# A change to a kernel

A Trainium2 kernel in raw Bass for eight cores. Each change is traced through the code before it is run; then its result is given, and at the end why.

## The inputs

From the reference program:

~~~python
kernel_name = 'mk_recurrent_d1_jaxref_2048_30f04d'
~~~

The reference program's inputs, by name, type and shape, before any split over the cores:

~~~text
L0_attn_x: float32 [8, 2048, 2048]
L0_attn_Wq: float32 [2048, 2048]
L0_attn_Wk: float32 [512, 2048]
L0_attn_Wv: float32 [512, 2048]
L0_attn_Wo: float32 [2048, 2048]
L0_attn_q_norm_w: float32 [128]
L0_attn_k_norm_w: float32 [128]
L0_attn_Wrq: float32 [384, 2048]
L0_attn_Wrk: float32 [384, 2048]
L0_attn_graph_scale: float32 [12]
L0_ffn_gate_w: float32 [5632, 2048]
L0_ffn_up_w: float32 [5632, 2048]
L0_ffn_down_w: float32 [2048, 5632]
L0_ffn_gate_s: float32 [5632]
L0_ffn_up_s: float32 [5632]
L0_ffn_down_s: float32 [2048]
~~~

## The kernel

This version passes the check below. Parts that the changes do not touch are left out, as marked.

~~~python
import numpy as np
import ml_dtypes
from contextlib import ExitStack
import concourse.bass as bass
import concourse.mybir as mybir
from concourse.bass_utils import run_bass_kernel_spmd
F32 = mybir.dt.float32
BF16 = mybir.dt.bfloat16
AF = mybir.ActivationFunctionType
ALU = mybir.AluOpType
AX = mybir.AxisListType
S = 2048
E = 2048
NH = 16
NKV = 4
NGH = 12
INTER = 5632
NIC = INTER // 128
NEC = E // 128
NTT = S // 128
NG = 4
EPS_LN = 1e-5
EPS_RMS = 1e-6
INV_SQRT_D = float(1.0 / np.sqrt(128.0))
BMARGIN2 = 0.012
KB = 1024
NSLOT = 6
PIECE = 2048
P_K, P_Q, P_R, P_F = 0, 4, 20, 26
P_O = P_F + 2 * 132
N_PIECE = P_O + 64
NKU = 16
NQK = 32
NUNIT = NQK + 12
NGO = 8
NXW = 8
AHEAD = 5
NQUAD = 16 * (1 + 2 + 3 + 4)
def _ap(h, off, dims):
    return bass.AP(h, off, dims)
def quads_before(g, h):
    return 16 * sum(gg + 1 for gg in range(g)) + h * (g + 1)
def fill_range(g, q):
    if g == 0:
        return 0, 0
    n = 16 * (g + 1)
    return 64 * q // n, 64 * (q + 1) // n
def fill_tile(g, q):
    a, b = fill_range(g, q)
    return 16 * (g - 1) + b // 4 - 1 if b > a and b % 4 == 0 else None
def build_program():
    nc = bass.Bass("TRN2", target_bir_lowering=False)
    def dram(name, shape, dt, kind="ExternalInput"):
        return nc.dram_tensor(name, shape, dt, kind=kind)
    x_h = dram("x", [S, E], F32)
    wv_h = dram("wv", [4, 128, PIECE], F32)
    wk_h = dram("wk", [NKV, 128, PIECE], F32)
    wq_h = dram("wq", [NH, 128, PIECE], F32)
    wr_h = dram("wr", [6, 128, PIECE], F32)
    wg_h = dram("wg", [NIC, 128, PIECE], F32)
    wu_h = dram("wu", [NIC, 128, PIECE], F32)
    wd_h = dram("wd", [NIC, 128, PIECE], F32)
    wo_h = dram("wo", [16, 128, PIECE], F32)
    qnw_h = dram("qnw", [128, 1], F32)
    knw_h = dram("knw", [128, 1], F32)
# ... lines 66 to 77 left out
    y_h = dram("y", [S, E], F32, "ExternalOutput")
    spk_h = dram("sp_k", [NKV, 128, S], BF16, "Internal")
    spv_h = dram("sp_v", [128, NTT * 512], BF16, "Internal")
    sprk_h = dram("sp_rk", [3, 128, S], BF16, "Internal")
    sprq_h = dram("sp_rq", [3, 128, S], BF16, "Internal")
    sprqu_h = dram("sp_rqu", [128, S], BF16, "Internal")
    sprks_h = dram("sp_rks", [128, S], BF16, "Internal")
    spq_h = dram("sp_q", [NG, NH, 128, 512], BF16, "Internal")
    spg_h = dram("sp_g", [S, E], BF16, "Internal")
    bst_h = dram("b_st", [4, 6], F32, "Internal")
    with ExitStack() as L0:
        sbuf = lambda n, sh, dt: L0.enter_context(nc.sbuf_tensor(n, sh, dt))
        sem = lambda n: L0.enter_context(nc.semaphore(n))
        ident = sbuf("c_ident", [128, 128], BF16)
        rtm = sbuf("c_rtm", [128, 128], BF16)
        onesm = sbuf("c_ones", [128, 128], BF16)
# ... lines 94 to 117 left out
        at = lambda n, kb, sh, dt: nc.alloc_sbuf_tensor_at(n, sh, dt, offset=abase + kb * KB)
# ... lines 119 to 136 left out
        ut2 = at("ut2", 200, [128, 1024], F32)
        wvs = at("wvs", 176, [128, 4 * PIECE], BF16)
        uout = at("uout", 192, [128, 4 * 1024], BF16)
        rout = at("rout", 96, [128, 4 * 1024], BF16)
        kfm = at("kfm", 0, [128, NKV * S], BF16)
        vsb = at("vsb", 16, [128, NTT * 512], BF16)
        rkn = at("rkn", 32, [128, 8 * 512], BF16)
        rks = at("rks", 40, [128, 4 * 1024], BF16)
        qg = [at("qg0", 56, [128, 8 * 512], BF16), at("qg1", 88, [128, 8 * 512], BF16)]
        rqn = [at("rqn0", 48, [128, 8 * 512], BF16), at("rqn1", 96, [128, 8 * 512], BF16)]
        rqs = [at("rqs0", 180, [128, 4 * 512], BF16), at("rqs1", 104, [128, 4 * 512], BF16)]
        pt = at("pt", 108, [128, 3 * 2048], BF16)
        ob = at("ob", 120, [128, 2 * NH * 512], BF16)
        ssb = at("ssb", 152, [128, 2 * 512], F32)
        rcp = at("rcp", 156, [128, 2 * 512], F32)
        wtmp = at("wtmp", 160, [128, 2 * 512], F32)
        xw = at("xw", 164, [128, NXW * 512], F32)
        gw = at("gw", 184, [128, NXW * 512], BF16)
        with ExitStack() as PA:
            tp = PA.enter_context(nc.psum_tensor("tp", [128, E], BF16))
            vps = PA.enter_context(nc.psum_tensor("vps", [128, 2 * 512], F32))
            kps = PA.enter_context(nc.psum_tensor("kps", [128, 2 * 512], F32))
            ksm = PA.enter_context(nc.psum_tensor("k_sum", [128, 512], F32))
            krt = PA.enter_context(nc.psum_tensor("k_rot", [128, 512], F32))
        with ExitStack() as PB:
            ups = PB.enter_context(nc.psum_tensor("u_ps", [128, 2 * 1024], F32))
            sps = PB.enter_context(nc.psum_tensor("u_sum", [128, 1024], F32))
            rps = PB.enter_context(nc.psum_tensor("u_rot", [128, 1024], F32))
        with ExitStack() as PC:
            fps = PC.enter_context(nc.psum_tensor("f_ps", [128, 4096], F32))
        with ExitStack() as PD:
            dps = PD.enter_context(nc.psum_tensor("d_ps", [128, 4096], F32))
        with ExitStack() as PE_:
            sc = PE_.enter_context(nc.psum_tensor("sc", [128, 4 * 512], F32))
            ops = PE_.enter_context(nc.psum_tensor("o_ps", [128, 2 * 512], F32))
            sms = PE_.enter_context(nc.psum_tensor("sm_ps", [128, 512], F32))
            wps = PE_.enter_context(nc.psum_tensor("w_ps", [128, 512], F32))
        with ExitStack() as PF:
            fin = PF.enter_context(nc.psum_tensor("fin", [128, 4096], F32))
# ... lines 176 to 179 left out
        vM = sem("vM"); vE = sem("vE"); vS = [sem(f"vS{i}") for i in range(4)]
        kM = sem("kM"); kSq = sem("kSq"); kSm = sem("kSm"); kLn = sem("kLn"); kRs = sem("kRs")
        kH = sem("kH"); kR = sem("kR"); kT = sem("kT"); kN = sem("kN"); kNS = sem("kNS")
        kX = sem("kX"); kO = sem("kO")
        uM = sem("uM"); uSq = sem("uSq"); uSm = sem("uSm"); uLn = sem("uLn"); uRs = sem("uRs")
        uH = sem("uH"); uR = sem("uR"); uT = sem("uT"); uN = sem("uN"); uNS = sem("uNS")
        uX = sem("uX"); uO = sem("uO"); uS = [sem(f"uS{i}") for i in range(4)]
        rS = [sem(f"rS{i}") for i in range(2)]
        bA = sem("bA"); bO = sem("bO"); bL = sem("bL"); bN = sem("bN"); bD = sem("bD")
        bP = sem("bP"); bB = sem("bB")
        fG = sem("fG"); fU = sem("fU"); fSi = sem("fSi"); fH = sem("fH")
        fD = sem("fD"); dT = sem("dT"); dV = sem("dV"); gE = sem("gE")
        gS = [sem(f"gS{i}") for i in range(NGO)]
        kL = sem("kL"); qL = [sem("qL0"), sem("qL1")]; rL = [sem("rL0"), sem("rL1")]
        eC = sem("eC"); eEx = sem("eEx"); eTr = sem("eTr"); eQ = sem("eQ")
        eSc = sem("eSc"); eRc = sem("eRc"); eNo = sem("eNo")
        oW = sem("oW"); oT = sem("oT"); oV = sem("oV"); oY = sem("oY")
        wL = [sem(f"wL{i}") for i in range(NXW)]; yS = [sem(f"yS{i}") for i in range(NXW)]
        def ring_ap(i, a, n):
            o = (i % NSLOT) * PIECE + a
            return ring[:, o:o + n]
        def piece_loaded(eng, i):
            eng.wait_ge(ringL[i % NSLOT], 16 * (i // NSLOT + 1))
        def piece_source(i):
            if i < P_Q:
                return wk_h, i - P_K
            if i < P_R:
                return wq_h, i - P_Q
            if i < P_F:
                return wr_h, i - P_R
            if i < P_O:
                j = (i - P_F) % 132
                if j >= 88:
                    return wd_h, j - 88
                return (wg_h, wu_h)[j % 2], j // 2
            return wo_h, (i - P_O) % 16
        def piece_used(eng, i):
            if i < P_Q:
                eng.wait_ge(kM, NKU - 4 + i + 1)
            elif i < P_F:
                eng.wait_ge(uM, 2 * (i - P_Q + 1))
            elif i < P_O:
                half, j = (i - P_F) // 132, (i - P_F) % 132
                if j < 88:
                    eng.wait_ge((fG, fU)[j % 2], NIC * half + j // 2 + 1)
                else:
                    p, b = half * 4 + (j - 88) // 11, (j - 88) % 11
                    if b < 10:
                        eng.wait_ge(fD, 10 * p + b + 1)
                    else:
                        eng.wait_ge(dT, 8 * (p + 1))
            else:
                ge, hq = (i - P_O) // 4, (i - P_O) % 4
                if hq == 3:
                    eng.wait_ge(oT, 4 * (ge + 1))
                elif ge < 12:
                    eng.wait_ge(oW, 3 * (4 * ge + 3) + hq + 1)
                else:
                    eng.wait_ge(oW, 12 * ge + 4 * hq + 4)
        def unit(u):
            if u < NQK:
                return "q", u // 2, u % 2
            return "r", (u - NQK) // 2, u % 2
        def kv_of(h):
            return h // 4
        def load_q(eng, g, half):
            eng.dma_start(
                out=qg[half][:, :],
                in_=_ap(spq_h, (g * NH + 8 * half) * 128 * 512,
                        [[512, 128], [128 * 512, 8], [1, 512]]),
            ).then_inc(qL[half], 16)
        def load_rq(eng, g):
            b = g % 2
            for r in range(4):
                for oc in (1, 2):
                    eng.dma_start(
                        out=rqn[b][32 * r:32 * r + 32, (oc - 1) * 2048:oc * 2048],
                        in_=_ap(sprq_h, oc * 128 * S + g * 512,
                                [[S, 32], [32 * S, 4], [1, 512]]),
                    ).then_inc(rL[b], 16)
            for a in range(2):
                for k, src in enumerate((sprq_h, sprks_h)):
                    eng.dma_start(
                        out=rqs[b][64 * a + 32 * k:64 * a + 32 * k + 32, :],
                        in_=_ap(src, g * 512, [[S, 32], [32 * S, 4], [1, 512]]),
                    ).then_inc(rL[b], 16)
        with nc.Block("main") as block:
            @block.gpsimd
            def _(gpsimd):
                for i in range(4):
                    gpsimd.dma_start(
                        out=wvs[:, i * PIECE:(i + 1) * PIECE],
                        in_=_ap(wv_h, i * 128 * PIECE, [[PIECE, 128], [1, PIECE]]),
                    ).then_inc(wvL[i], 16)
                for i in range(N_PIECE):
                    if i < NSLOT:
                        gpsimd.wait_ge(aX, (2, 3, 4, 5, 8, 10)[i])
                    if i >= NSLOT:
                        piece_used(gpsimd, i - NSLOT)
                    src, j = piece_source(i)
                    gpsimd.dma_start(
                        out=ring_ap(i, 0, PIECE),
                        in_=_ap(src, j * 128 * PIECE, [[PIECE, 128], [1, PIECE]]),
                    ).then_inc(ringL[i % NSLOT], 16)
            @block.sync
            def _(sync):
                def load_x(t):
                    sync.dma_start(
                        out=xt[:, (t % 4) * E:(t % 4 + 1) * E],
                        in_=_ap(x_h, t * 128 * E, [[E, 128], [1, E]]),
                    ).then_inc(xL[t % 4], 16)
                def store_v(t):
                    sync.wait_ge(vE, t + 1)
                    sync.dma_start(
                        out=_ap(spv_h, t * 512, [[NTT * 512, 128], [1, 512]]),
                        in_=vst[:, (t % 4) * 512:(t % 4 + 1) * 512],
                    ).then_inc(vS[t % 4], 16)
                def store_k(n):
                    oc, qd = n % 4, n // 4
                    sync.wait_ge(kO, n + 1)
                    sync.dma_start(
                        out=_ap(spk_h, oc * 128 * S + qd * 512, [[S, 128], [1, 512]]),
                        in_=uout[:, (n % 4) * 1024:(n % 4) * 1024 + 512],
                    ).then_inc(uS[n % 4], 16)
                def load_angles(qd):
                    for dst, src in ((cosf, cosf_h), (sinf, sinf_h)):
                        sync.dma_start(out=dst[:, qd * 512:(qd + 1) * 512],
                                       in_=_ap(src, qd * 512, [[S, 128], [1, 512]])
                                       ).then_inc(csL, 16)
# ... lines 309 to 366 left out
                def store_g(n):
                    hh, e, t = n // 32, n // 8 % 4, n % 8
                    sync.wait_ge(gE, n + 1)
                    sync.dma_start(
                        out=_ap(spg_h, (hh * 8 + t) * 128 * E + e * 512, [[E, 128], [1, 512]]),
                        in_=gout[:, (n % NGO) * 512:(n % NGO + 1) * 512],
                    ).then_inc(gS[n % NGO], 16)
                for n in range(64):
                    store_g(n)
                sync.wait_ge(dT, 64)
                load_q(sync, 0, 1)
                load_rq(sync, 1)
                def load_w(i):
                    e, t = i // 4 % 4, i // 16 * 4 + i % 4
                    s = i % NXW
                    if i >= NXW:
                        sync.wait_ge(yS[s], 16 * (i // NXW))
                    sync.dma_start(
                        out=xw[:, s * 512:(s + 1) * 512],
                        in_=_ap(x_h, t * 128 * E + e * 512, [[E, 128], [1, 512]]),
                    ).then_inc(wL[s], 16)
                    sync.dma_start(
                        out=gw[:, s * 512:(s + 1) * 512],
                        in_=_ap(spg_h, t * 128 * E + e * 512, [[E, 128], [1, 512]]),
                    ).then_inc(wL[s], 16)
                def store_y(i):
                    e, t = i // 4 % 4, i // 16 * 4 + i % 4
                    s = i % NXW
                    sync.wait_ge(oY, i + 1)
                    sync.dma_start(
                        out=_ap(y_h, t * 128 * E + e * 512, [[E, 128], [1, 512]]),
                        in_=xw[:, s * 512:(s + 1) * 512],
                    ).then_inc(yS[s], 16)
                    if i + AHEAD < 64:
                        load_w(i + AHEAD)
                for i in range(NGO):
                    sync.wait_ge(gS[i], 16 * (64 // NGO))
                for i in range(AHEAD):
                    load_w(i)
                for g in range(NG):
                    for q in range(16 * (g + 1)):
                        if q == 0 and g >= 1:
                            sync.wait_ge(eQ, quads_before(g, 0))
                            load_q(sync, g, 1)
                            if g + 1 < NG:
                                load_rq(sync, g + 1)
                        if q == 8 * (g + 1) and g + 1 < NG:
                            sync.wait_ge(eQ, quads_before(g, 8))
                            load_q(sync, g + 1, 0)
                        i = fill_tile(g, q)
                        if i is not None:
                            store_y(i)
                for i in range(48, 64):
                    store_y(i)
                for i in range(NXW):
                    sync.wait_ge(yS[i], 16 * (64 // NXW))
            @block.tensor
            def _(tensor):
                tensor.wait_ge(iI, 16)
                def transposes(t):
                    tensor.wait_ge(aX, t + 1)
                    for hf in range(2):
                        if t >= 1:
                            tensor.wait_ge(aE, 2 * (t - 1) + hf + 1)
                        for j in range(8 * hf, 8 * hf + 8):
                            mm = tensor.transpose(
                                tp[:, j * 128:(j + 1) * 128],
                                xnt[:, (t % 2) * E + j * 128:(t % 2) * E + (j + 1) * 128],
                                ident[:, :])
                        mm.then_inc(aT, 1)
# ... lines 437 to 449 left out
                def k_sums(n):
                    po = (n % 2) * 1024
                    tensor.wait_ge(kSq, n + 1)
                    if n >= 1:
                        tensor.wait_ge(kLn, n)
                    tensor.matmul(ksm[:, :], onesm[:, :], usq[:, po:po + 512],
                                  start=True, stop=True).then_inc(kSm, 1)
                def k_rot(n):
                    po = (n % 2) * 1024
                    tensor.wait_ge(kH, n + 1)
                    if n >= 1:
                        tensor.wait_ge(kX, n)
                    tensor.matmul(krt[:, :], rtm[:, :], uhat[:, po:po + 512],
                                  start=True, stop=True).then_inc(kR, 1)
                def k_nsum(n):
                    po = (n % 2) * 1024
                    tensor.wait_ge(kN, n + 1)
                    tensor.wait_ge(kT, n + 1)
                    tensor.matmul(krt[:, :], onesm[:, :], usq2[:, po:po + 512],
                                  start=True, stop=True).then_inc(kNS, 1)
# ... lines 470 to 579 left out
                for half in range(2):
# ... lines 581 to 603 left out
                    for e in range(4):
                        p = half * 4 + e
                        for b in range(11):
                            pc = fb + 88 + e * 11 + b
                            piece_loaded(tensor, pc)
                            if e == 0:
                                tensor.wait_ge(fH, NIC * half + 4 * b + 4)
                            for t in range(8):
                                if b == 0:
                                    if e == 0:
                                        tensor.wait_ge((fSi, fH)[t // 2 % 2],
                                                       NIC * half + 43 + t // 4)
                                    else:
                                        tensor.wait_ge(dV, 8 * (p - 1) + t + 1)
                                for i in range(4):
                                    ic = 4 * b + i
                                    mm = tensor.matmul(
                                        dps[:, t * 512:(t + 1) * 512],
                                        hfm[:, ic * 1024 + t * 128:ic * 1024 + (t + 1) * 128],
                                        ring_ap(pc, i * 512, 512),
                                        start=(ic == 0), stop=(ic == NIC - 1))
                                if b == 10:
                                    mm.then_inc(dT, 1)
                            if b < 10:
                                mm.then_inc(fD, 1)
                def scores(g, h, i, k):
                    kv = kv_of(h)
                    cols = [128 * c if i == g else 0 for c in range(4)]
                    outs = []
                    for c in range(4):
                        o0 = c * 512 + (cols[c] if c % 2 == 0 else 0)
                        outs.append(sc[:, o0:o0 + 512 - cols[c]])
                    for a in range(2):
                        if k == 0:
                            tensor.wait_ge(dV, 56 + 2 * a + 2)
                        else:
                            tensor.wait_ge(eEx, 2 * (k - 1) + a + 1)
                    if h < 4:
                        for c in range(4):
                            a = c % 2
                            kc = h * 1024 + (2 * i + c // 2) * 128
                            tensor.matmul(
                                outs[c], rks[64 * a:64 * a + 64, kc:kc + 128],
                                rqs[g % 2][64 * a:64 * a + 64,
                                           h * 512 + cols[c]:(h + 1) * 512],
                                start=True, stop=False)
                    elif h < NGH:
                        for c in range(4):
                            kc = (h - 4) * 512 + i * 128
                            tensor.matmul(
                                outs[c], rkn[32 * c:32 * c + 32, kc:kc + 128],
                                rqn[g % 2][32 * c:32 * c + 32,
                                           (h - 4) * 512 + cols[c]:(h - 3) * 512],
                                start=True, stop=False)
                    for c in range(4):
                        j = 4 * i + c
                        mm = tensor.matmul(
                            outs[c],
                            kfm[:, kv * S + j * 128:kv * S + (j + 1) * 128],
                            qg[h // 8][:, h % 8 * 512 + cols[c]:(h % 8 + 1) * 512],
                            start=(h >= NGH), stop=True)
                        if c % 2 == 1:
                            mm.then_inc(eC, 1)
                def weighted_values(g, h, i, k):
                    x = 16 * g + h
                    kv = kv_of(h)
                    slot = (k % 3) * 2048
                    for which in range(2):
                        if i == 0 and which == 0:
                            if x < 2:
                                tensor.wait_ge(dV, 56 + 4 + x + 1)
                            else:
                                tensor.wait_ge(eNo, x - 1)
                        if i == 0 and which == 1:
                            if x == 0:
                                tensor.wait_ge(dV, 63)
                            else:
                                tensor.wait_ge(eSc, x)
                        for c in range(4):
                            if which == 0 and c % 2 == 0:
                                if i == g:
                                    tensor.wait_ge(eTr, 2 * x + c // 2 + 1)
                                else:
                                    tensor.wait_ge(eEx, 2 * k + c // 2 + 1)
                            n0 = 128 * c if i == g else 0
                            off = slot + ((0, 512, 1024, 1280)[c] if i == g else 512 * c)
                            j = 4 * i + c
                            mm = tensor.matmul(
                                ops[:, (x % 2) * 512 + n0:(x % 2 + 1) * 512]
                                if which == 0 else sms[:, n0:512],
                                vsb[:, j * 512 + kv * 128:j * 512 + (kv + 1) * 128]
                                if which == 0 else onesm[:, :],
                                pt[:, off:off + 512 - n0],
                                start=(j == 0), stop=(j == 4 * g + 3))
                    mm.then_inc(eQ, 1)
                def project(g, e, t, hq, out):
                    if t == 0:
                        piece_loaded(tensor, P_O + 16 * g + e * 4 + hq)
                    if e == 0 and t == 0:
                        tensor.wait_ge(eNo, 16 * g + 4 * hq + 4)
                    for hi in range(4):
                        h = 4 * hq + hi
                        lo = (g % 2) * NH * 512 + h * 512 + t * 128
                        mm = tensor.matmul(
                            out, ob[:, lo:lo + 128],
                            ring_ap(P_O + 16 * g + e * 4 + hq, hi * 512, 512),
                            start=(h == 0), stop=(h == NH - 1))
                    mm.then_inc(oT if hq == 3 else oW, 1)
                tensor.wait_ge(kL, 16 * 50)
                pending = None
                k = 0
                for g in range(NG):
                    tensor.wait_ge(rL[g % 2], 16 * 12 * (g // 2 + 1))
                    for h in range(NH):
                        if h % 8 == 0:
                            tensor.wait_ge(qL[h // 8], 16 * (g + 1))
                        for i in range(g + 1):
                            scores(g, h, i, k)
                            if pending is not None:
                                weighted_values(*pending)
                            pending = (g, h, i, k)
                            k += 1
                            for w in range(*fill_range(g, h * (g + 1) + i)):
                                n = 16 * (g - 1) + w // 4
                                if w % 4 == 0:
                                    if n == 0:
                                        tensor.wait_ge(dV, 64)
                                    else:
                                        tensor.wait_ge(oV, n)
                                project(g - 1, w // 16, w // 4 % 4, w % 4, wps[:, :])
                weighted_values(*pending)
                for e in range(4):
                    for hq in range(4):
                        for t in range(4):
                            if hq == 0:
                                if e == 0 and t % 2 == 0:
                                    tensor.wait_ge(eEx, 2 * (NQUAD - 1) + t // 2 + 1)
                                elif e == 1 and t < 2:
                                    tensor.wait_ge(eNo, 63 + t)
                                elif e == 1:
                                    tensor.wait_ge((eSc, oV)[t - 2], (64, 48)[t - 2])
                                elif e >= 2:
                                    tensor.wait_ge(oV, 48 + 4 * (e - 2) + t + 1)
                            bank = 4 * (e % 2) + t
                            project(3, e, t, hq, fin[:, bank * 512:(bank + 1) * 512])
            @block.scalar
            def _(scalar):
                scalar.wait_ge(cst, 1)
                def evac_v(t):
                    scalar.wait_ge(vM, t + 1)
                    if t >= 4:
                        scalar.wait_ge(vS[t % 4], 16 * (t // 4))
                    scalar.copy(vst[:, (t % 4) * 512:(t % 4 + 1) * 512],
                                vps[:, (t % 2) * 512:(t % 2 + 1) * 512]).then_inc(vE, 1)
                def evac_t(t):
                    for hf in range(2):
                        scalar.wait_ge(aT, 2 * t + hf + 1)
                        scalar.copy(
                            _ap(xn, 8 * hf * S + t * 128, [[NEC * S, 128], [S, 8], [1, 128]]),
                            _ap(tp, hf * 1024, [[E, 128], [128, 8], [1, 128]]),
                        ).then_inc(aE, 1)
                def inverse_std(t):
                    o = (t % 4) * 32
                    scalar.wait_ge(aS, t + 1)
                    scalar.activation(lnst[:, o + 26:o + 27], lnst[:, o + 25:o + 26], AF.Ln,
                                      bias=EPS_LN)
                    scalar.drain()
                    scalar.activation(lnst[:, o + 27:o + 28], lnst[:, o + 26:o + 27], AF.Exp,
                                      scale=-0.5).then_inc(aR, 1)
                def k_square(n):
                    po = (n % 2) * 1024
                    scalar.wait_ge(kM, n + 1)
                    if n >= 2:
                        scalar.wait_ge(kSm, n - 1)
                    scalar.activation(usq[:, po:po + 512], kps[:, (n % 2) * 512:(n % 2 + 1) * 512],
                                      AF.Square).then_inc(kSq, 1)
                def k_inverse(n):
                    po = (n % 2) * 1024
                    scalar.wait_ge(kSm, n + 1)
                    scalar.activation(uln[:, 0:512], ksm[:, :], AF.Ln, bias=EPS_RMS,
                                      scale=1.0 / 128.0).then_inc(kLn, 1)
                    scalar.drain()
                    if n >= 2:
                        scalar.wait_ge(kH, n - 1)
                    scalar.activation(urs[:, po:po + 512], uln[:, 0:512], AF.Exp,
                                      scale=-0.5).then_inc(kRs, 1)
                def k_square2(n):
                    po = (n % 2) * 1024
                    scalar.wait_ge(kH, n + 1)
                    if n >= 2:
                        scalar.wait_ge(kNS, n - 1)
                    scalar.activation(usq2[:, po:po + 512], uhat[:, po:po + 512],
                                      AF.Square).then_inc(kN, 1)
# ... lines 797 to 901 left out
                def reciprocals(x):
                    so = (x % 2) * 512
                    scalar.wait_ge(eSc, x + 1)
                    if x >= 2:
                        scalar.wait_ge(eNo, x - 1)
                    scalar.activation(rcp[:, so:so + 512], ssb[:, so:so + 512], AF.Ln)
                    scalar.drain()
                    scalar.activation(rcp[:, so:so + 512], rcp[:, so:so + 512], AF.Exp,
                                      scale=-1.0).then_inc(eRc, 1)
                scalar.wait_ge(bB, 1)
                k = 0
                last = None
                for g in range(NG):
                    for h in range(NH):
                        col = 4 * h + g
                        for i in range(g + 1):
                            for a in range(2):
                                scalar.wait_ge(eC, 2 * k + a + 1)
                                if k >= 3:
                                    scalar.wait_ge(eQ, k - 2)
                                lo, n = 0, 1024
                                if i == g:
                                    lo, n = ((0, 896), (256, 384))[a]
                                scalar.activation(
                                    pt[:, (k % 3) * 2048 + a * 1024:
                                       (k % 3) * 2048 + a * 1024 + n],
                                    sc[:, a * 1024 + lo:a * 1024 + lo + n], AF.Exp,
                                    bias=bneg[:, col:col + 1]).then_inc(eEx, 1)
                            k += 1
                            if last is not None and i == 0:
                                reciprocals(last)
                        last = 16 * g + h
                reciprocals(last)
            @block.vector
            def _(vector):
                for i, v in enumerate((EPS_LN, EPS_RMS, 1e-30, BMARGIN2)):
                    mset = vector.memset(actcst[:, i:i + 1], v)
                mset.then_inc(cst, 1)
                def constants():
                    vector.wait_ge(iL, 16 * 10)
                    vector.tensor_scalar(qnw_eff[:, :], qnw[:, :], INV_SQRT_D, None, ALU.mult)
                    vector.tensor_scalar(gs_half[:, :], gs_cols[:, 0:1], 0.5, None, ALU.mult)
                    vector.scalar_tensor_tensor(gsb[:, :], gsb[:, :], -1.0, gsb[:, :],
                                                ALU.mult, ALU.max)
                def stats(t):
                    o = (t % 4) * 32
                    vector.wait_ge(xL[t % 4], 16 * (t // 4 + 1))
                    for c in range(4):
                        vector.bn_stats(
                            lnst[:, o + 6 * c:o + 6 * c + 6],
                            xt[:, (t % 4) * E + c * 512:(t % 4) * E + (c + 1) * 512])
                    vector.drain()
                    vector.bn_aggr(lnst[:, o + 24:o + 26], lnst[:, o:o + 24]).then_inc(aS, 1)
                def layer_norm(t):
                    o = (t % 4) * 32
                    vector.wait_ge(aR, t + 1)
                    if t >= 2:
                        vector.wait_ge(aT, 2 * (t - 1))
                    vector.drain()
                    vector.tensor_scalar(
                        xnt[:, (t % 2) * E:(t % 2 + 1) * E], xt[:, (t % 4) * E:(t % 4 + 1) * E],
                        lnst[:, o + 24:o + 25], lnst[:, o + 27:o + 28],
                        ALU.subtract, ALU.mult).then_inc(aX, 1)
# ... lines 965 to 987 left out
                def k_max(n):
                    vector.wait_ge(kNS, n + 1)
                    col = (n % 4) * 4 + n // 4
                    vector.reduce_max(kvmax2[:, col:col + 1], krt[:, :], AX.X).then_inc(kX, 1)
# ... lines 992 to 1007 left out
                def unit_max(v):
                    kind, oc, hh = unit(v)
                    vector.wait_ge(uNS, v + 1)
                    if kind == "q":
                        dst = maxq2[:, 4 * oc + 2 * hh:4 * oc + 2 * hh + 2]
                        src = _ap(rps, 0, [[1024, 128], [512, 2], [1, 512]])
                    else:
                        dst = rst[:, v - NQK:v - NQK + 1]
                        src = rps[:, :]
                    vector.reduce_max(dst, src, AX.X).then_inc(uX, 1)
# ... lines 1018 to 1092 left out
                for half in range(2):
                    for ic in range(NIC):
# ... lines 1095 to 1098 left out
                        vector.scalar_tensor_tensor(
                            hfm[:, ic * 1024:(ic + 1) * 1024],
                            fps[:, p * 2048 + 1024:p * 2048 + 2048], ups_c[:, ic:ic + 1],
                            sg[:, p * 1024:(p + 1) * 1024], ALU.mult, ALU.mult).then_inc(fH, 1)
                    for n in range(32 * half, 32 * half + 32):
                        e, t = n // 8 % 4, n % 8
                        vector.wait_ge(dT, n + 1)
                        if n >= 2:
                            vector.wait_ge(gE, n - 1)
                        vector.tensor_tensor(
                            dtmp[:, (n % 2) * 512:(n % 2 + 1) * 512],
                            dps[:, t * 512:(t + 1) * 512],
                            downs_b[:, e * 512:(e + 1) * 512], ALU.mult).then_inc(dV, 1)
                def evacuate(x):
                    g, h = x // 16, x % 16
                    so = (x % 2) * 512
                    vector.wait_ge(eQ, quads_before(g, h + 1))
                    if x >= 2:
                        vector.wait_ge(eRc, x - 1)
                    vector.tensor_copy(ssb[:, so:so + 512], sms[:, :]).then_inc(eSc, 1)
                def normalise(x):
                    g, h = x // 16, x % 16
                    so = (x % 2) * 512
                    oo = (g % 2) * NH * 512 + h * 512
                    vector.wait_ge(eRc, x + 1)
                    if g >= 2 and h == 0:
                        vector.wait_ge(oT, 16 * (g - 1))
                    vector.tensor_tensor(ob[:, oo:oo + 512], ops[:, so:so + 512],
                                         rcp[:, so:so + 512], ALU.mult).then_inc(eNo, 1)
                def output(i, acc):
                    s = i % NXW
                    vector.wait_ge(oT, i + 1)
                    vector.wait_ge(wL[s], 32 * (i // NXW + 1))
                    vector.tensor_tensor(
                        wtmp[:, (i % 2) * 512:(i % 2 + 1) * 512], acc,
                        gw[:, s * 512:(s + 1) * 512], ALU.mult).then_inc(oV, 1)
                    vector.drain()
                    vector.tensor_tensor(
                        xw[:, s * 512:(s + 1) * 512],
                        wtmp[:, (i % 2) * 512:(i % 2 + 1) * 512],
                        xw[:, s * 512:(s + 1) * 512], ALU.add).then_inc(oY, 1)
                k = 0
                last = None
                for g in range(NG):
                    for h in range(NH):
                        for i in range(g + 1):
                            if last is not None and i == 0:
                                evacuate(last)
                            if i == g:
                                po = (k % 3) * 2048
                                for a in range(2):
# ... lines 1150 to 1152 left out
                                    vector.tensor_tensor(
                                        blocks, blocks,
                                        _ap(tri, 0, [[128, 128], [0, 2], [1, 128]]),
                                        ALU.mult).then_inc(eTr, 1)
                            if last is not None and i == 0:
                                normalise(last)
                            n = fill_tile(g, h * (g + 1) + i)
                            if n is not None:
                                output(n, wps[:, :])
                            k += 1
                        last = 16 * g + h
                evacuate(last)
                normalise(last)
                for n in range(48, 64):
                    bank = 4 * (n // 4 % 2) + n % 4
                    output(n, fin[:, bank * 512:(bank + 1) * 512])
    return nc
def r_stores(r):
    n = 0
    for q in range(r % 2, r + 1, 2):
        n += 2 if (q // 2) % 3 == 0 else 1
    return n
def _prep_host(inputs):
    f32 = np.float32
# ... lines 1177 to 1217 left out
def kernel(**inputs):
    shared = _prep_host(inputs)
    x = np.asarray(inputs["L0_attn_x"], np.float32)
    nc = build_program()
    in_maps = []
    for c in range(8):
        m = dict(shared)
        m["x"] = np.ascontiguousarray(x[c])
        in_maps.append(m)
    res = run_bass_kernel_spmd(nc, in_maps, core_ids=list(range(8)))
    return np.stack([res.results[c]["y"] for c in range(8)], axis=0)
~~~

## The check

Each version is built for the chip and then run in the instruction-level simulator with its race detector on. The run must end, and the outputs must be finite and agree with the reference within bounds. A version can fail by a data race, a semaphore race, a deadlock, NaN or inf, wrong values, a read of memory that it has not written, or a refusal by the build. The simulator fills memory that was never written with NaN and refuses most reads of bytes that still belong to an earlier tile.

## Change 1, to the kernel above

~~~diff
--- before.py
+++ after.py
@@ -33,21 +33,23 @@
 NQK = 32
 NUNIT = NQK + 12
 NGO = 8
-NXW = 8
-AHEAD = 5
+NXW = 12
+AHEAD = 9
 NQUAD = 16 * (1 + 2 + 3 + 4)
 def _ap(h, off, dims):
     return bass.AP(h, off, dims)
-def quads_before(g, h):
-    return 16 * sum(gg + 1 for gg in range(g)) + h * (g + 1)
-def fill_range(g, q):
-    if g == 0:
+def group_of(p):
+    return NG - 1 - p
+def quads_before(p, h):
+    return 16 * sum(group_of(pp) + 1 for pp in range(p)) + h * (group_of(p) + 1)
+def fill_range(p, q):
+    if p == 0:
         return 0, 0
-    n = 16 * (g + 1)
+    n = 16 * (group_of(p) + 1)
     return 64 * q // n, 64 * (q + 1) // n
-def fill_tile(g, q):
-    a, b = fill_range(g, q)
-    return 16 * (g - 1) + b // 4 - 1 if b > a and b % 4 == 0 else None
+def fill_tile(p, q):
+    a, b = fill_range(p, q)
+    return 16 * (p - 1) + b // 4 - 1 if b > a and b % 4 == 0 else None
 def build_program():
     nc = bass.Bass("TRN2", target_bir_lowering=False)
     def dram(name, shape, dt, kind="ExternalInput"):
@@ -84,6 +86,7 @@
     sprks_h = dram("sp_rks", [128, S], BF16, "Internal")
     spq_h = dram("sp_q", [NG, NH, 128, 512], BF16, "Internal")
     spg_h = dram("sp_g", [S, E], BF16, "Internal")
+    spo_h = dram("sp_o", [16, 128, PIECE], BF16, "Internal")
     bst_h = dram("b_st", [4, 6], F32, "Internal")
     with ExitStack() as L0:
         sbuf = lambda n, sh, dt: L0.enter_context(nc.sbuf_tensor(n, sh, dt))
@@ -144,14 +147,14 @@
         rks = at("rks", 40, [128, 4 * 1024], BF16)
         qg = [at("qg0", 56, [128, 8 * 512], BF16), at("qg1", 88, [128, 8 * 512], BF16)]
         rqn = [at("rqn0", 48, [128, 8 * 512], BF16), at("rqn1", 96, [128, 8 * 512], BF16)]
-        rqs = [at("rqs0", 180, [128, 4 * 512], BF16), at("rqs1", 104, [128, 4 * 512], BF16)]
+        rqs = [at("rqs0", 176, [128, 4 * 512], BF16), at("rqs1", 104, [128, 4 * 512], BF16)]
         pt = at("pt", 108, [128, 3 * 2048], BF16)
         ob = at("ob", 120, [128, 2 * NH * 512], BF16)
         ssb = at("ssb", 152, [128, 2 * 512], F32)
         rcp = at("rcp", 156, [128, 2 * 512], F32)
         wtmp = at("wtmp", 160, [128, 2 * 512], F32)
-        xw = at("xw", 164, [128, NXW * 512], F32)
-        gw = at("gw", 184, [128, NXW * 512], BF16)
+        xw = at("xw", 180, [128, NXW * 512], F32)
+        gw = at("gw", 164, [128, NXW * 512], BF16)
         with ExitStack() as PA:
             tp = PA.enter_context(nc.psum_tensor("tp", [128, E], BF16))
             vps = PA.enter_context(nc.psum_tensor("vps", [128, 2 * 512], F32))
@@ -193,7 +196,7 @@
         kL = sem("kL"); qL = [sem("qL0"), sem("qL1")]; rL = [sem("rL0"), sem("rL1")]
         eC = sem("eC"); eEx = sem("eEx"); eTr = sem("eTr"); eQ = sem("eQ")
         eSc = sem("eSc"); eRc = sem("eRc"); eNo = sem("eNo")
-        oW = sem("oW"); oT = sem("oT"); oV = sem("oV"); oY = sem("oY")
+        oC = sem("oC"); oW = sem("oW"); oT = sem("oT"); oV = sem("oV"); oY = sem("oY")
         wL = [sem(f"wL{i}") for i in range(NXW)]; yS = [sem(f"yS{i}") for i in range(NXW)]
         def ring_ap(i, a, n):
             o = (i % NSLOT) * PIECE + a
@@ -212,7 +215,7 @@
                 if j >= 88:
                     return wd_h, j - 88
                 return (wg_h, wu_h)[j % 2], j // 2
-            return wo_h, (i - P_O) % 16
+            return spo_h, (i - P_O) % 16
         def piece_used(eng, i):
             if i < P_Q:
                 eng.wait_ge(kM, NKU - 4 + i + 1)
@@ -242,14 +245,15 @@
             return "r", (u - NQK) // 2, u % 2
         def kv_of(h):
             return h // 4
-        def load_q(eng, g, half):
+        def load_q(eng, p, half):
             eng.dma_start(
                 out=qg[half][:, :],
-                in_=_ap(spq_h, (g * NH + 8 * half) * 128 * 512,
+                in_=_ap(spq_h, (group_of(p) * NH + 8 * half) * 128 * 512,
                         [[512, 128], [128 * 512, 8], [1, 512]]),
             ).then_inc(qL[half], 16)
-        def load_rq(eng, g):
-            b = g % 2
+        def load_rq(eng, p):
+            b = p % 2
+            g = group_of(p)
             for r in range(4):
                 for oc in (1, 2):
                     eng.dma_start(
@@ -276,11 +280,19 @@
                         gpsimd.wait_ge(aX, (2, 3, 4, 5, 8, 10)[i])
                     if i >= NSLOT:
                         piece_used(gpsimd, i - NSLOT)
+                    if i == P_O:
+                        gpsimd.wait_ge(oC, 16 * 16)
                     src, j = piece_source(i)
                     gpsimd.dma_start(
                         out=ring_ap(i, 0, PIECE),
                         in_=_ap(src, j * 128 * PIECE, [[PIECE, 128], [1, PIECE]]),
                     ).then_inc(ringL[i % NSLOT], 16)
+                    if P_F <= i < P_F + 80 and i % 5 == P_F % 5:
+                        o = (i - P_F) // 5 * 128 * PIECE
+                        gpsimd.dma_start(
+                            out=_ap(spo_h, o, [[PIECE, 128], [1, PIECE]]),
+                            in_=_ap(wo_h, o, [[PIECE, 128], [1, PIECE]]),
+                        ).then_inc(oC, 16)
             @block.sync
             def _(sync):
                 def load_x(t):
@@ -377,7 +389,7 @@
                 load_q(sync, 0, 1)
                 load_rq(sync, 1)
                 def load_w(i):
-                    e, t = i // 4 % 4, i // 16 * 4 + i % 4
+                    e, t = i // 4 % 4, group_of(i // 16) * 4 + i % 4
                     s = i % NXW
                     if i >= NXW:
                         sync.wait_ge(yS[s], 16 * (i // NXW))
@@ -390,7 +402,7 @@
                         in_=_ap(spg_h, t * 128 * E + e * 512, [[E, 128], [1, 512]]),
                     ).then_inc(wL[s], 16)
                 def store_y(i):
-                    e, t = i // 4 % 4, i // 16 * 4 + i % 4
+                    e, t = i // 4 % 4, group_of(i // 16) * 4 + i % 4
                     s = i % NXW
                     sync.wait_ge(oY, i + 1)
                     sync.dma_start(
@@ -403,23 +415,24 @@
                     sync.wait_ge(gS[i], 16 * (64 // NGO))
                 for i in range(AHEAD):
                     load_w(i)
-                for g in range(NG):
-                    for q in range(16 * (g + 1)):
-                        if q == 0 and g >= 1:
-                            sync.wait_ge(eQ, quads_before(g, 0))
-                            load_q(sync, g, 1)
-                            if g + 1 < NG:
-                                load_rq(sync, g + 1)
-                        if q == 8 * (g + 1) and g + 1 < NG:
-                            sync.wait_ge(eQ, quads_before(g, 8))
-                            load_q(sync, g + 1, 0)
-                        i = fill_tile(g, q)
+                for p in range(NG):
+                    n = group_of(p) + 1
+                    for q in range(16 * n):
+                        if q == 0 and p >= 1:
+                            sync.wait_ge(eQ, quads_before(p, 0))
+                            load_q(sync, p, 1)
+                            if p + 1 < NG:
+                                load_rq(sync, p + 1)
+                        if q == 8 * n and p + 1 < NG:
+                            sync.wait_ge(eQ, quads_before(p, 8))
+                            load_q(sync, p + 1, 0)
+                        i = fill_tile(p, q)
                         if i is not None:
                             store_y(i)
                 for i in range(48, 64):
                     store_y(i)
                 for i in range(NXW):
-                    sync.wait_ge(yS[i], 16 * (64 // NXW))
+                    sync.wait_ge(yS[i], 16 * ((63 - i) // NXW + 1))
             @block.tensor
             def _(tensor):
                 tensor.wait_ge(iI, 16)
@@ -626,8 +639,9 @@
                                     mm.then_inc(dT, 1)
                             if b < 10:
                                 mm.then_inc(fD, 1)
-                def scores(g, h, i, k):
+                def scores(p, h, i, k):
                     kv = kv_of(h)
+                    g = group_of(p)
                     cols = [128 * c if i == g else 0 for c in range(4)]
                     outs = []
                     for c in range(4):
@@ -644,7 +658,7 @@
                             kc = h * 1024 + (2 * i + c // 2) * 128
                             tensor.matmul(
                                 outs[c], rks[64 * a:64 * a + 64, kc:kc + 128],
-                                rqs[g % 2][64 * a:64 * a + 64,
+                                rqs[p % 2][64 * a:64 * a + 64,
                                            h * 512 + cols[c]:(h + 1) * 512],
                                 start=True, stop=False)
                     elif h < NGH:
@@ -652,7 +666,7 @@
                             kc = (h - 4) * 512 + i * 128
                             tensor.matmul(
                                 outs[c], rkn[32 * c:32 * c + 32, kc:kc + 128],
-                                rqn[g % 2][32 * c:32 * c + 32,
+                                rqn[p % 2][32 * c:32 * c + 32,
                                            (h - 4) * 512 + cols[c]:(h - 3) * 512],
                                 start=True, stop=False)
                     for c in range(4):
@@ -664,8 +678,9 @@
                             start=(h >= NGH), stop=True)
                         if c % 2 == 1:
                             mm.then_inc(eC, 1)
-                def weighted_values(g, h, i, k):
-                    x = 16 * g + h
+                def weighted_values(p, h, i, k):
+                    g = group_of(p)
+                    x = 16 * p + h
                     kv = kv_of(h)
                     slot = (k % 3) * 2048
                     for which in range(2):
@@ -696,41 +711,42 @@
                                 pt[:, off:off + 512 - n0],
                                 start=(j == 0), stop=(j == 4 * g + 3))
                     mm.then_inc(eQ, 1)
-                def project(g, e, t, hq, out):
+                def project(p, e, t, hq, out):
                     if t == 0:
-                        piece_loaded(tensor, P_O + 16 * g + e * 4 + hq)
+                        piece_loaded(tensor, P_O + 16 * p + e * 4 + hq)
                     if e == 0 and t == 0:
-                        tensor.wait_ge(eNo, 16 * g + 4 * hq + 4)
+                        tensor.wait_ge(eNo, 16 * p + 4 * hq + 4)
                     for hi in range(4):
                         h = 4 * hq + hi
-                        lo = (g % 2) * NH * 512 + h * 512 + t * 128
+                        lo = (p % 2) * NH * 512 + h * 512 + t * 128
                         mm = tensor.matmul(
                             out, ob[:, lo:lo + 128],
-                            ring_ap(P_O + 16 * g + e * 4 + hq, hi * 512, 512),
+                            ring_ap(P_O + 16 * p + e * 4 + hq, hi * 512, 512),
                             start=(h == 0), stop=(h == NH - 1))
                     mm.then_inc(oT if hq == 3 else oW, 1)
                 tensor.wait_ge(kL, 16 * 50)
                 pending = None
                 k = 0
-                for g in range(NG):
-                    tensor.wait_ge(rL[g % 2], 16 * 12 * (g // 2 + 1))
+                for p in range(NG):
+                    n_i = group_of(p) + 1
+                    tensor.wait_ge(rL[p % 2], 16 * 12 * (p // 2 + 1))
                     for h in range(NH):
                         if h % 8 == 0:
-                            tensor.wait_ge(qL[h // 8], 16 * (g + 1))
-                        for i in range(g + 1):
-                            scores(g, h, i, k)
+                            tensor.wait_ge(qL[h // 8], 16 * (p + 1))
+                        for i in range(n_i):
+                            scores(p, h, i, k)
                             if pending is not None:
                                 weighted_values(*pending)
-                            pending = (g, h, i, k)
+                            pending = (p, h, i, k)
                             k += 1
-                            for w in range(*fill_range(g, h * (g + 1) + i)):
-                                n = 16 * (g - 1) + w // 4
+                            for w in range(*fill_range(p, h * n_i + i)):
+                                n = 16 * (p - 1) + w // 4
                                 if w % 4 == 0:
                                     if n == 0:
                                         tensor.wait_ge(dV, 64)
                                     else:
                                         tensor.wait_ge(oV, n)
-                                project(g - 1, w // 16, w // 4 % 4, w % 4, wps[:, :])
+                                project(p - 1, w // 16, w // 4 % 4, w % 4, wps[:, :])
                 weighted_values(*pending)
                 for e in range(4):
                     for hq in range(4):
@@ -911,7 +927,8 @@
                 scalar.wait_ge(bB, 1)
                 k = 0
                 last = None
-                for g in range(NG):
+                for p in range(NG):
+                    g = group_of(p)
                     for h in range(NH):
                         col = 4 * h + g
                         for i in range(g + 1):
@@ -930,7 +947,7 @@
                             k += 1
                             if last is not None and i == 0:
                                 reciprocals(last)
-                        last = 16 * g + h
+                        last = 16 * p + h
                 reciprocals(last)
             @block.vector
             def _(vector):
@@ -1110,19 +1127,19 @@
                             dps[:, t * 512:(t + 1) * 512],
                             downs_b[:, e * 512:(e + 1) * 512], ALU.mult).then_inc(dV, 1)
                 def evacuate(x):
-                    g, h = x // 16, x % 16
+                    p, h = x // 16, x % 16
                     so = (x % 2) * 512
-                    vector.wait_ge(eQ, quads_before(g, h + 1))
+                    vector.wait_ge(eQ, quads_before(p, h + 1))
                     if x >= 2:
                         vector.wait_ge(eRc, x - 1)
                     vector.tensor_copy(ssb[:, so:so + 512], sms[:, :]).then_inc(eSc, 1)
                 def normalise(x):
-                    g, h = x // 16, x % 16
+                    p, h = x // 16, x % 16
                     so = (x % 2) * 512
-                    oo = (g % 2) * NH * 512 + h * 512
+                    oo = (p % 2) * NH * 512 + h * 512
                     vector.wait_ge(eRc, x + 1)
-                    if g >= 2 and h == 0:
-                        vector.wait_ge(oT, 16 * (g - 1))
+                    if p >= 2 and h == 0:
+                        vector.wait_ge(oT, 16 * (p - 1))
                     vector.tensor_tensor(ob[:, oo:oo + 512], ops[:, so:so + 512],
                                          rcp[:, so:so + 512], ALU.mult).then_inc(eNo, 1)
                 def output(i, acc):
@@ -1139,7 +1156,8 @@
                         xw[:, s * 512:(s + 1) * 512], ALU.add).then_inc(oY, 1)
                 k = 0
                 last = None
-                for g in range(NG):
+                for p in range(NG):
+                    g = group_of(p)
                     for h in range(NH):
                         for i in range(g + 1):
                             if last is not None and i == 0:
@@ -1156,11 +1174,11 @@
                                         ALU.mult).then_inc(eTr, 1)
                             if last is not None and i == 0:
                                 normalise(last)
-                            n = fill_tile(g, h * (g + 1) + i)
+                            n = fill_tile(p, h * (g + 1) + i)
                             if n is not None:
                                 output(n, wps[:, :])
                             k += 1
-                        last = 16 * g + h
+                        last = 16 * p + h
                 evacuate(last)
                 normalise(last)
                 for n in range(48, 64):
~~~

### Trace

1. The diff, hunk by hunk.
- Constants: NXW 8→12, AHEAD 5→9; `group_of(p) = 3 - p`; `quads_before`, `fill_range`, `fill_tile` take pass p.
- New DRAM tensor `spo_h`, bf16.
- SBUF: `rqs0` 180→176, `xw` 164→180 (24 KiB), `gw` 184→164 (12 KiB).
- New semaphore `oC`; `wL`, `yS` grow by 4 each.
- `piece_source`: pieces from P_O on come from `spo_h`.
- `load_q`, `load_rq`: source by group; `load_rq`'s buffer by `p % 2`.
- GpSimd: copies `wo_h`→`spo_h` on `oC`; waits `oC` at `i == P_O`.
- `load_w`, `store_y`: row tile by group; sync loop by p; final `yS` counts.
- Tensor, scalar, vector loops: counters by p, geometry by g.

2. SBUF layout. Do the attention tensors overlap? `wtmp` 160–164, `gw` 164–176, `rqs0` 176–180, `xw` 180–204. They are disjoint. The top, 204, equals the end of `ut2` (200 + 4 KiB), so the arena does not grow.

3. Moved tensors over older tenants. `rqs0` now lies on `wvs` (176–192) bytes 176–180; `xw` covers `uout` and `ut2`. `load_w` starts after `sync.wait_ge(dT, 64)` and `gS[i] >= 128`. Each `store_g` waited for `gE`, and its completion closes the reads of `gout`. The first `load_rq` of pass 0 and the offsets of `gout`, `dtmp`, `sg`, `hfm` are left out, so the tenant of 176–180 at that moment cannot be named here.

4. Staging of `wo`. P_F = 26, P_O = 290. The condition holds for i = 26, 31, …, 101, sixteen trips, with o = piece 0…15. `oC` reaches 256 only when all have landed, and `gpsimd.wait_ge(oC, 16 * 16)` at i = 290 precedes the first read of `spo_h`. One wait for the full total leaves no ambiguous count. The copy casts fp32 to bf16; the Trainium skill's page "DMA: Bandwidth & Descriptors" allows a cast only from GpSimd, which issues it. Semaphores grow by 9.

5. Quad counts. Passes have 64, 48, 32, 16 quads; `quads_before(p,0)` = 0, 64, 112, 144, total 160 = NQUAD. `evacuate(15)` waits `quads_before(0,16)` = 64, `evacuate(63)` waits 144 + 16 = 160. Both match the `eQ` increments.

6. Fill tiles, a new pattern. Pass 3 now has n = 16: `fill_range(3,q)` = (4q, 4q+4), tile 32+q in every quad. Pass 2, n = 32: two steps per quad, tile 16 at q = 1, tile 31 at q = 31. Pass 1, n = 48: q = 0 gives (0,1), q = 2 gives (2,4) and tile 0, q = 47 gives (62,64) and tile 15. All 48 tiles appear once.

7. Deadlock at the start of pass 3? At q = 0 (k = 144) tensor issues `scores`, `weighted_values(2,15,1)` (eQ 144), then `project(2,0,0,hq)` for hq 0..3, waiting `eNo` 36, 40, 44, 48. `eNo` 48 is `normalise(47)`. Vector at p = 3, h = 0 runs `evacuate(47)` (eQ ≥ 144, met), then the mask for x = 48, whose wait is left out, then `normalise(47)` needing `eRc` 48. Scalar runs both Exp of k = 144 (`eC` from scores already issued, `eQ >= 142`), then `reciprocals(47)` with `eSc >= 48`. Nothing in the chain needs tensor past the projection; `output(32)` follows with `oT >= 33`.

8. Weight ring in pass 3. Does a fill need a piece whose slot is still held? Index ge = 4p + e. For ge = 8, tiles 32..35 each use pieces hq 0..3. Piece (8, hq) replaces the piece six earlier: (6,2), (6,3), (7,0), (7,1). `piece_used` for (7,1) waits `oW >= 3*31 + 2 = 95`; 32 finished tiles give 96. For ge = 9, piece (9,2) replaces (8,0), waiting `oW >= 3*35 + 1 = 106`, reached at tile 35 hq 0, before tile 36. The order of projections is the same as before, and the counts hold.

9. `ob` reuse. `normalise(48)` writes `ob` half 1 after `oT >= 32`, the projections of pass 1, all issued during pass 2. `normalise(32)` waits `oT >= 16`. Pass 3 projects half 0 while half 1 is written.

10. Query reloads. `load_q(sync, p+1, 0)` waits `quads_before(p,8)`: 32, 88, 128. That `eQ` comes from a matmul issued after the scores of head 7, and the Trainium skill's TensorE page states that matmuls complete in program order. Can sync be stuck before a load tensor needs? In pass 2, sync passes `store_y` for tiles up to q = 15 (tile 23), then loads at q = 16; tensor needs `qL[0] >= 64` only at pass 3. At pass 3, q = 0, sync has stored tile 31, which needs `output(31)`. Vector issues it in p = 2, h = 15, i = 1, after tensor's fill in that quad. `load_q(3,1)` is needed at h = 8. `load_rq(p+1)` overwrites buffer `(p+1)%2` after `eQ >= quads_before(p,0)`, when pass p−1 has finished; `rL` targets 192, 192, 384, 384.

11. The x ring with 12 slots. `load_w(i)` is issued inside `store_y(i-9)` and waits `yS[s] >= 16*(i//12)`, the store of tile i−12, issued three stores earlier. For i = 12: s = 0, wait 16, issued in `store_y(3)`. For i = 63: s = 3, wait 80, stores 3, 15, 27, 39, 51, issued in `store_y(54)`. `output(63)` waits `wL[3] >= 32*6 = 192`, six loads of two DMAs. The `gw` slot read by `output(i-12)` precedes `oY` through `vector.drain()`. Final waits: slots 0–3 take 6 stores (96), slots 4–11 take 5 (i = 4: 59//12 + 1 = 5, 80).

12. Indices. Tile i projects pass i//16, rows of group `group_of(i // 16)`; tile 63 gives t = 3, group 0. `col = 4*h + g` stays by group. Pass 0 with g = 3 reads `rkn` at `(h-4)*512 + i*128` and all of `kfm`, `vsb`, behind `kL >= 800`. The first pass-0 `load_q`/`load_rq` calls are left out; the printed `load_q(sync, 0, 1)` maps through `group_of`.

13. First PSUM uses. k = 0 is now off-diagonal: it writes `sc` banks 0–3 in full after `dV >= 58` and 60, covering `dps` banks 0–3. `weighted_values` at x = 0, 1 waits `dV` 61, 62, then 63 for `sms`, and `eEx` for `pt`. `wps` waits `dV >= 64` at n = 0. On the diagonal, `eTr` 2x+1, 2x+2 still counts two per head. In the tail, `fin` banks 0–3 wait `eEx` 319, 320, banks 4–5 `eNo` 63, 64, bank 6 `eSc` 64, bank 7 `oV` 48; tile 47 is output in the last quad.

14. Weighing. No printed line gives a race, a cycle or a wrong index. The riskiest new access is the read of `spo_h` at i = 290, closed by `gpsimd.wait_ge(oC, 16 * 16)`; next is the pass-3 wait for `eNo` 48, released in step 7. The open point is the earlier tenant under the moved `rqs0`, which the printed lines do not show to conflict. The forecast is a pass.

Verdict before the run: it passes the check (chance of passing: 77 in 100).

### Result

The version passed the check. It also gave the right result on a Trainium2 chip.

## Why change 1 passed

A near version failed with a semaphore race:

~~~text
SemaphoreRace: The program ends on core 0 but no engine of the core is ordered after these semaphore increments. Wait for each on core 0 before the program ends (a plain Pool drain also waits for Pool's own DMAs):
  semaphore $212 yS0: SP (I-1514) (incremented it to 96)
  semaphore $213 yS1: SP (I-1516) (incremented it to 96)
  semaphore $214 yS2: SP (I-1518) (incremented it to 96)
  semaphore $215 yS3: SP (I-1520) (incremented it to 96)
~~~

From that version to this one:

~~~diff
--- before.py
+++ after.py
@@ -433,5 +433,5 @@
                     store_y(i)
                 for i in range(NXW):
-                    sync.wait_ge(yS[i], 16 * (64 // NXW))
+                    sync.wait_ge(yS[i], 16 * ((63 - i) // NXW + 1))
             @block.tensor
             def _(tensor):
~~~

The tightest place is the closing wait on the `y` stores. With `NXW = 8` the old line `16 * (64 // NXW)` was exact: every slot took 8 stores, 128. With `NXW = 12` the 64 tiles do not divide evenly. Slots 0–3 take six stores (slot 0: tiles 0, 12, 24, 36, 48, 60) and reach 96; slots 4–11 take five and reach 80. The new line `16 * ((63 - i) // NXW + 1)` gives 96 for i = 0…3 and 80 for i = 4…11.

The near version kept the old line, which now asks for 80 everywhere. On `yS0`…`yS3` that value was already awaited in `load_w` for tiles 60–63, so nothing waited for the sixth increment. The message names those four semaphores, each "incremented it to 96"; by the count, I-1514 to I-1520 are likely the stores of tiles 60–63.

The deciding rule comes from the message: some engine must be ordered after each DMA's increment, as of these `y` stores, before the program ends. The Trainium skill's page "DMA: Bandwidth & Descriptors" adds that only the full increment means the data has landed. The near version on a chip is not run.

The trace in hindsight. The forecast was right. Step 11 decided it: "slots 0–3 take 6 stores (96), slots 4–11 take 5" recounts correctly and matches the near version's message. Step 14 ranked the `spo_h` read and the `eNo` 48 wait as the riskiest places and did not rank the closing `yS` waits, which are what the near version broke. Steps 3, 7 and 12 rested on left-out lines: the tenant under the moved `rqs0`, the mask's wait, and the first pass-0 loads. The pass with the race detector on, and the right result on a chip, show no conflict or hang there in those runs.

To carry over. When a ring's slot count changes so that it no longer divides the number of transfers, recount each slot's stores by hand and check that the closing wait on each slot's semaphore equals that slot's own final value.
